# A change to a kernel

A Trainium2 kernel in raw Bass. Each change is traced through the code before it is run; then its result is given, and at the end why.

## The inputs

From the reference program:

~~~python
kernel_name = 'mk_gps_d2_gnn_r16_dc8b11'
~~~

The reference program's inputs, by name, type and shape:

~~~text
x: float32 [6250, 256]
src: int32 [106250]
dst: int32 [106250]
edge_attr_4: float32 [106250, 4]
edge_attr_8: float32 [106250, 8]
node_vec1: float32 [6250, 1]
L0_gnn_W: float32 [256, 256]
L0_gnn_att_src: float32 [4, 64]
L0_gnn_att_dst: float32 [4, 64]
L0_gnn_bias: float32 [256]
L0_mix_w_qkv: float32 [256, 768]
L0_mix_b_qkv: float32 [768]
L0_mix_kln_g: float32 [32]
L0_mix_kln_b: float32 [32]
L0_mix_vln_g: float32 [32]
L0_mix_vln_b: float32 [32]
L0_mix_w1: float32 [256, 256]
L0_mix_b1: float32 [256]
L0_mix_w2: float32 [256, 256]
L0_mix_b2: float32 [256]
L0_ffn_Wr: float32 [256, 8]
L0_ffn_br: float32 [8]
L0_ffn_W1: float32 [8, 256, 512]
L0_ffn_b1: float32 [8, 512]
L0_ffn_W2: float32 [8, 512, 256]
L0_ffn_b2: float32 [8, 256]
L0_ffn_gamma: float32 [256]
L0_ffn_beta: float32 [256]
L1_gnn_sc_w0: float32 [64, 64]
L1_gnn_sc_w1: float32 [64, 64]
L1_gnn_lin1_w0: float32 [64, 64]
L1_gnn_lin1_w1: float32 [64, 64]
L1_gnn_fc_w1: float32 [8, 64]
L1_gnn_fc_w2: float32 [64, 256]
L1_gnn_lin2_w00: float32 [64, 64]
L1_gnn_lin2_w01: float32 [64, 64]
L1_gnn_lin2_w10: float32 [64, 64]
L1_gnn_lin2_w11: float32 [64, 64]
L1_mix_Wqkv: float32 [1536, 256]
L1_mix_Wout: float32 [256, 512]
L1_mix_bout: float32 [256]
L1_ffn_attention_mask: float32 [8, 1, 1, 256]
L1_ffn_wr: float32 [256, 1]
L1_ffn_br: float32 [1]
L1_ffn_w1: float32 [256, 1024]
L1_ffn_b1: float32 [1024]
L1_ffn_w2: float32 [1024, 256]
L1_ffn_b2: float32 [256]
~~~

## The kernel

This version passes the check below. Parts that the changes do not touch are left out, as marked.

~~~python
from contextlib import ExitStack, contextmanager
import concourse.bass as bass
from concourse import mybir
F32 = mybir.dt.float32
I32 = mybir.dt.int32
BF16 = mybir.dt.bfloat16
U32 = mybir.dt.uint32
U16 = mybir.dt.uint16
ALU = mybir.AluOpType
ACT = mybir.ActivationFunctionType
AX = mybir.AxisListType
N = 6250
C = 256
R = 125
TILES = N // R
CH = 2 * R
CHUNKS = N // CH
E = 106250
P = 128
# ... lines 20 to 29 left out
NB = 2
QB = FULL // NB
H0, D0 = 4, 64
# ... lines 33 to 42 left out
TAB0 = C + H0
# ... lines 44 to 52 left out
def sweep(eng, n, body, m=2, ahead=1):
    for u in range(m):
        body(u, u % m, u, u)
    blocks = (n - ahead - m) // m
    with eng.Fori(1, blocks + 1) as k:
        for r in range(m):
            body(k * m + r, r, m, m * blocks + m - 1)
    for u in range(m + m * blocks, n):
        body(u, u % m, u, u)
# ... lines 62 to 88 left out
def hold(eng, sem, value):
    eng.wait_ge(sem, value)
    eng.nop(nofuse=True)
# ... lines 92 to 104 left out
        last = nc.vector.tensor_scalar(xn[:, t, :], x[:, t, :], rn[:, t, 0:1], rn[:, t, 1:2], ALU.mult, ALU.add)
    return last
def front0(env, acc, den, iota, adst_all):
    nc, a, sem, ident, ones, stats = (env[k] for k in ("nc", "a", "sem", "ident", "ones", "stats"))
# ... lines 109 to 111 left out
    with ExitStack() as ctx:
        sb = lambda n, s, d=F32: ctx.enter_context(nc.sbuf_tensor("f0_" + n, s, d))
        pb = lambda n, s: ctx.enter_context(nc.psum_tensor("f0_" + n, s, F32))
# ... lines 115 to 118 left out
        xt = sb("xt", [R, 4, 2, C])
# ... lines 120 to 122 left out
        xnT = sb("xnT", [128, 4, 2, CH])
# ... lines 124 to 132 left out
        pT, pH, pX = pb("pT", [128, 2, 512]), pb("pH", [128, 2, 512]), pb("pX", [P, NB, 512])
# ... lines 134 to 138 left out
        s_var, s_rstd, s_rn, s_xn, s_T, s_xnT, s_h, s_hrow = (
# ... lines 140 to 142 left out
        with nc.Block() as block:
            @block.sync
            def _(sp):
                def load(u, s):
                    rows_dma(sp, xt[:, s, :, :], x_v[u], s_x[s])
# ... lines 148 to 151 left out
                def store(u, s):
                    sp.wait_ge(s_xnT, u + 1)
                    sp.dma_start(env["xnT_d"][0][:, :, bass.ds(u * CH, CH)], xnT[:, s, :, :]).then_inc(s_sx[s], 16)
                    sp.wait_ge(s_hrow, 2 * u + 2)
                    rows_dma(sp, tab_v[u], hrow[:, s, :, 0:TAB0], s_st[s])
                def step(u, s, lo, hi):
                    if lo >= 4:
                        sp.wait_ge(s_xn, u - 3)
                    load(u, s)
                    if lo == 3:
                        edges(0, "dst", s_dst)
                        sp.dma_start(tailM[:, :], a["dst"][FULL * GE:E].rearrange("(o e) -> o e", o=1)).then_inc(s_dst, 16)
                    if lo == 5:
                        edges(1, "src", s_src)
                    if lo >= 5:
                        store(u - 5, (s - 5) % 4)
# ... lines 168 to 183 left out
                def step(u, s, lo, hi):
                    hold(pool, s_var, u + 1)
                    nc.gpsimd.tensor_tensor(out=rn[:, s % 2, :, 0], in0=ve[:, s % 2, :], in1=mhalf[:, :], op=ALU.pow)\
                      .then_inc(s_rstd, 1)
                    if hi < 12 or lo == CHUNKS - 1:
                        n = min(lo, 12)
                        end = NPAD if n == 12 else n * ZC + ZC
                        nc.gpsimd.memset(acc[:, :, n * ZC:end], 0.0)
                        nc.gpsimd.memset(den[:, n * ZC:end], 0.0)
# ... lines 193 to 270 left out
            def _(act):
# ... lines 272 to 285 left out
                def normalize(u, s, lo):
# ... lines 287 to 289 left out
                    for t in range(2):
                        last = nc.scalar.activation(xn[:, s % 2, t, :], xt[:, s, t, :], ACT.Identity,
                                                    bias=rn[:, s % 2, t, 1:2], scale=rn[:, s % 2, t, 0:1])
                    last.then_inc(s_xn, 1)
                def turn(u, s, lo):
                    if lo >= 4:
                        hold(act, s_sx[s], (u // 4) * 16)
                    hold(act, s_T, u + 1)
                    nc.scalar.copy(xnT[:, s, :, :], pT[:, s % 2, 0:2 * CH].rearrange("p (k n) -> p k n", k=2))\
                      .then_inc(s_xnT, 1)
# ... lines 300 to 389 left out
def edges0(env, acc, den, pI, adst_all):
    nc, a, sem, ident, ones = (env[k] for k in ("nc", "a", "sem", "ident", "ones"))
    srcI, baseI, g0, g0b = env["srcI"], env["baseI"], env["g0"], env["g0b"]
# ... lines 393 to 395 left out
    with ExitStack() as ctx:
        sb = lambda n, s, d=F32: ctx.enter_context(nc.sbuf_tensor("e0_" + n, s, d))
        pb = lambda n, s: ctx.enter_context(nc.psum_tensor("e0_" + n, s, F32))
# ... lines 399 to 413 left out
        pT = pb("pT", [128, 1024])
        pE = pb("pE", [P, 512])
        pU = pb("pU", [128, 2, 512])
# ... lines 417 to 421 left out
        s_ix, s_oh, s_T, s_ohT, s_E, s_lg, s_ed, s_p, s_ohp, s_acc, s_add = (
# ... lines 423 to 440 left out
        s_blank, s_zd, s_ew, s_kw, s_wo, s_t1, s_tc1 = (
            sem("ahead_" + n) for n in ("blank", "zeros", "weights", "key_weights", "out_weights", "turned", "copied"))
        s_td1 = [sem(f"ahead_stored{i}") for i in range(2)]
        s_am, s_amT, s_am1, s_amr, s_amrc, s_amb, s_dt, s_zp, s_gb, s_ad = (
            sem("tab_" + n) for n in ("max", "T", "max1", "row", "row_copied", "broadcast", "ready", "pad", "self", "store"))
        def one_pass():
            with nc.Block() as block:
                @block.gpsimd
                def _(pool):
                    def step(g, s, lo, hi, k):
                        hold(pool, s_ix, g + 1)
                        for j in range(GT):
                            nc.gpsimd.indirect_dma_start(
                                out=rows[:, s, j, :], out_offset=None, in_=env["tab0"],
                                in_offset=bass.IndirectOffsetOnAxis(ap=ix[:, s, j:j + 1], axis=0))\
                              .then_inc(s_gat[s], 16)
                    blocks(pool, step)
                @block.sync
                def _(sp):
# ... lines 460 to 478 left out
                    def fold_weights():
                        sp.dma_start(w1[:, :, :], a["L0_mix_w1"].rearrange("(k p) n -> p k n", p=128)).then_inc(s_ew, 16)
                        sp.dma_start(b1c[:, :], a["L0_mix_b1"].rearrange("(k p) -> p k", p=128)).then_inc(s_ew, 16)
                        sp.dma_start(gk[:, 0, :], a["L0_mix_kln_g"].rearrange("(o d) -> o d", o=1).broadcast_to([128, HD]))\
                          .then_inc(s_ew, 16)
                        sp.dma_start(gk[:, 1, :], a["L0_mix_kln_b"].rearrange("(o d) -> o d", o=1).broadcast_to([128, HD]))\
                          .then_inc(s_ew, 16)
                        for h in range(4):
                            for i, n in enumerate(("L0_mix_vln_g", "L0_mix_vln_b")):
                                sp.dma_start(gv[HD * h:HD * (h + 1), i:i + 1], a[n].rearrange("(d o) -> d o", o=1))\
                                  .then_inc(s_ew, 16)
                    def query_biases():
                        bq = a["L0_mix_b_qkv"].rearrange("(h s d o) -> h s d o", s=3, d=HD, o=1)
                        for h in range(8):
                            sp.dma_start(bqc[HD * (h % 4):HD * (h % 4 + 1), h // 4:h // 4 + 1], bq[h, 0]).then_inc(s_ew, 16)
                    def edge_mlp():
                        sp.wait_ge(s_zd, 16)
                        for j in range(T1):
                            sp.dma_start(env["ew1_d"][8 * j:8 * j + 8, j // 2, 64 * (j % 2):64 * (j % 2) + 64],
                                         a["L1_gnn_fc_w1"]).then_inc(s_ew, 16)
                        for r in range(2):
                            for i, b in enumerate((0, 3, 2, 1)):
                                sp.dma_start(env["ew2_d"][64 * r:64 * r + 64, 64 * i:64 * i + 64],
                                             a["L1_gnn_fc_w2"][:, 64 * b:64 * b + 64]).then_inc(s_ew, 16)
# ... lines 503 to 510 stand in the diff
                        sp.dma_start(gam[0:R, 0, :], row_bc(a["L0_ffn_gamma"], R)).then_inc(s_ew, 16)
                        sp.dma_start(gam[0:R, 1, :], row_bc(a["L0_ffn_beta"], R)).then_inc(s_ew, 16)
                    def ahead(lo, hi):
                        if lo == SLOTS - 1:
                            blanks()
                            turned_ahead()
                        if lo == LATE:
# ... lines 518 to 524 left out
                        if lo == GROUPS - 1:
                            for i in range(2):
                                sp.wait_ge(s_td1[i], 48)
                            sp.wait_ge(s_ew, 16 * (12 + 8 + T1 + 8 + 7))
# ... lines 529 to 541 left out
                def _(act):
                    def stage(g, s, lo):
                        if lo >= SLOTS:
                            hold(act, s_acc, g - SLOTS + 1)
                        nc.scalar.copy(ix[:, s, :], srcI[:, bass.ds(g * GT, GT)]).then_inc(s_ix, 1)
                    def turn(g, s, lo):
                        if lo >= 2:
                            hold(act, s_E, g - 1)
                        hold(act, s_T, g + 1)
                        nc.scalar.copy(ohT[:, s % 2, :, :],
                                       pT[0:W, 0:P * GT].rearrange("p (j e) -> p j e", e=P))\
                          .then_inc(s_ohT, 1)
                    def store_turned(n):
                        b, k = n // 2, n % 2
                        to = (env["wkv1_d"][:, k, 512 * b:512 * b + 512] if n < 4 else
                              env["woT1_d"][:, 2 * k:2 * k + 2, :].rearrange("p k c -> p (k c)"))
                        act.wait_ge(s_tc1, n + 1)
                        act.dma_start(to, turned1[:, n % 2, :]).then_inc(s_td1[n % 2], 16)
                        if n == 1:
                            act.dma_start(wk1[:, 0, :].rearrange("p (k f) -> p k f", k=2),
                                          a["L1_mix_Wout"].rearrange("(k p) f -> p k f", p=128)).then_inc(s_wo, 16)
                    def step(g, s, lo, hi, k):
# ... lines 564 to 577 left out
                        nc.scalar.activation(p[:, s % 3, :, 0:H0], ee[:, 2 + s % 2, :, :], ACT.Exp).then_inc(s_p, 1)
# ... lines 579 to 742 left out
                def _(pe):
                    def turn(g, s, lo):
                        if lo >= 1:
                            pe.wait_ge(s_ohT, g)
                        hold(pe, s_oh, g + 1)
                        for j in range(GT):
                            last = nc.tensor.transpose(pT[0:W, P * j:P * (j + 1)], oh[:, s, j, :], ident[:, :])
                        last.then_inc(s_T, 1)
# ... lines 751 to 759 left out
                    def sums(g, s, lo):
# ... lines 761 to 763 left out
                        for j in range(GT):
                            for k in range(2):
                                nc.tensor.matmul(pU[:, s % 2, 2 * W * k:2 * W * (k + 1)], rows[:, s, j, 128 * k:128 * k + 128],
                                                 ohp[:, s % 3, j, 2 * k:2 * k + 2, :], start=j + k == 0, stop=j == GT - 1,
                                                 skip_group_check=True)
# ... lines 769 to 807 left out
                            nc.tensor.matmul(pS[:, 0:260], env["zeros"][0:1, :],
                                             env["zeros"][0:1, 0:65].unsqueeze(1).broadcast_to([1, 4, 65]), start=True,
                                             stop=False, skip_group_check=True).then_inc(s_kv, 1)
                            nc.tensor.matmul(pKV[:, :], env["zeros"][0:1, :],
                                             env["zeros"][0:1, :].unsqueeze(1).broadcast_to([1, 4, 128]), start=True,
                                             stop=True).then_inc(s_kv, 1)
# ... lines 814 to 861 left out
        with nc.Block() as block:
# ... lines 863 to 900 left out
            def _(v):
# ... lines 902 to 908 left out
                for g in range(2):
                    last = nc.vector.tensor_scalar(kdiag[:, g, :], ident[:, :], ksum[:, g:g + 1], None, ALU.mult)
# ... lines 911 to 939 left out
                nc.vector.tensor_copy(m1[:, :, :], pU[:, :, 0:C]).then_inc(s_f["mc"], 1)
                v.wait_ge(s_f["g"], 1)
                nc.vector.tensor_tensor(out=g0[:, :, :], in0=pG[:, :, 0:C], in1=w1[:, :, :], op=ALU.add)
                nc.vector.tensor_tensor(out=g0b[:, :], in0=pQ[:, 0, 0:2], in1=b1c[:, :], op=ALU.add)
                v.drain()
def row_bc(ap, parts):
    return ap.rearrange("(o n) -> o n", o=1).broadcast_to([parts, ap.shape[0]])
def back0(env, acc, den):
    nc, a, sem, ident, ones, stats = (env[k] for k in ("nc", "a", "sem", "ident", "ones", "stats"))
    cv = env["chunk_view"]
    g0, g0b, pself = env["g0"], env["g0b"], env["pself"]
    x_v, tab_v, x1_v = cv(env["x_in"]), cv(env["tab0"]), cv(env["x_d"][0])
    with ExitStack() as ctx:
# ... lines 953 to 964 stand in the diff
        ya = sb("ya", [R, 2, C])
        yb = sb("yb", [R, 2, C])
        xx = sb("xx", [R, 2, 2, C])
        x1 = sb("x1", [R, 2, 2, C])
        xn1 = sb("xn1", [R, 2, 2, C])
# ... lines 970 to 980 stand in the diff
            sem("b0_" + n) for n in ("sums", "U", "H", "gelu", "O", "x1", "var", "rstd", "scales", "xn1", "T", "xT", "den",
                                     "read", "xsum", "xscale", "xx"))
        with nc.Block() as block:
            @block.sync
            def _(sp):
                def load(u, s):
                    rows_dma(sp, xt[:, s, :, :], x_v[u], s_ld[s])
                    rows_dma(sp, ht[:, s, :, :], tab_v[u], s_ld[s])
                    sp.dma_start(xnT[:, s, :, :], env["xnT_d"][0][:, :, bass.ds(u * CH, CH)]).then_inc(s_ld[s], 16)
# ... lines 990 to 1008 stand in the diff
                    sp.wait_ge(s_sx[i], 16 * n)
            @block.scalar
            def _(act):
                def pick(u, s, lo):
                    if lo >= 2:
# ... lines 1014 to 1031 stand in the diff
                                                    bias=rn[:, s, t, 1:2], scale=rn[:, s, t, 0:1])
                    last.then_inc(s_xn1, 1)
# ... lines 1034 to 1063 stand in the diff
                pool.drain()
                def step(u, s, lo, hi):
                    hold(pool, s_var, u + 1)
                    nc.gpsimd.tensor_tensor(out=rn[:, s, :, 0], in0=ve[:, :], in1=mhalf[:, :], op=ALU.pow)\
                      .then_inc(s_rstd, 1)
                sweep(pool, CHUNKS, step)
            @block.vector
            def _(v):
                def scales(u, s, lo):
# ... lines 1073 to 1101 stand in the diff
                    nc.vector.tensor_tensor(out=yb[:, :, :], in0=ya[:, :, :],
                                            in1=pU[:, s, :].rearrange("p (t c) -> p t c", t=2), op=ALU.add)
                    v.drain().then_inc(s_rd, 1)
                    if lo >= 1:
                        finish(u - 1, 1 - s)
                    nc.vector.tensor_tensor(
                        out=ya[:, :, :].rearrange("p t (h c) -> p t h c", h=H0),
                        in0=yb[:, :, :].rearrange("p t (h c) -> p t h c", h=H0),
                        in1=dn[:, :, :].unsqueeze(3).broadcast_to([R, 2, H0, D0]), op=ALU.mult)
                    v.drain()
                    v.wait_ge(s_xx, u + 1)
                    nc.vector.tensor_tensor(out=yb[:, :, :], in0=ya[:, :, :], in1=xx[:, s, :, :], op=ALU.add)
                    v.drain()
                    v.wait_ge(s_O, u + 1)
                    if lo >= 2:
                        v.wait_ge(s_xn1, u - 1)
                        v.wait_ge(s_st[s], (u // 2) * 32)
                    nc.vector.tensor_tensor(out=x1[:, s, :, :], in0=yb[:, :, :],
# ... lines 1120 to 1134 stand in the diff
                    for t in range(2):
# ... lines 1136 to 1154 stand in the diff
                    if lo >= 1:
                        pe.wait_ge(s_xT, u)
                    for k in range(2):
                        for t in range(2):
# ... lines 1159 to 1192 stand in the diff
    x1_v, x2_v = cv(env["x_d"][0]), cv(env["x_d"][1])
    NF = 2 * F0 // 128
    with ExitStack() as ctx:
        sb = lambda n, s, d=F32: ctx.enter_context(nc.sbuf_tensor("m_" + n, s, d))
        pb = lambda n, s: ctx.enter_context(nc.psum_tensor("m_" + n, s, F32))
        w1 = sb("w1", [128, 2, 2, F0])
        w2 = sb("w2", [128, NF, C])
        b1 = sb("b1", [128, NF])
# ... lines 1201 to 1206 left out
        xnT = sb("xnT", [128, 4, 2, CH])
# ... lines 1208 to 1217 left out
        xT = sb("xT", [128, 2, 2, CH])
        pH, pO, pT = pb("pH", [128, NF // 2, 512]), pb("pO", [R, 512]), pb("pT", [128, 512])
# ... lines 1220 to 1229 left out
        lin, trow, bout = env["g0"][:, :, 0:128], sb("trow", [R, 2, 2, C]), sb("bout", [R, C])
# ... lines 1231 to 1245 left out
        s_ld = [sem(f"m_load{i}") for i in range(4)]
        s_st = [sem("m_store0"), sem("m_store1")]
        s_sx = [sem("m_storeT0"), sem("m_storeT1")]
        s_H, s_g, s_O, s_Or, s_x2, s_var, s_rstd, s_xn2, s_T, s_xT = (
            sem("m_" + n) for n in ("H", "gelu", "O", "Oread", "x2", "var", "rstd", "xn2", "T", "xT"))
        with nc.Block() as block:
            @block.sync
            def _(sp):
                def load(u, s):
                    rows_dma(sp, x1[:, s, :, :], x1_v[u], s_ld[s])
                    sp.dma_start(xnT[:, s, :, :], env["xnT_d"][1][:, :, bass.ds(u * CH, CH)]).then_inc(s_ld[s], 16)
# ... lines 1257 to 1300 left out
                def store(u, s):
                    sp.wait_ge(s_x2, u + 1)
                    rows_dma(sp, x2_v[u], xo[:, s, :, :], s_st[s])
                    sp.wait_ge(s_xT, u + 1)
                    sp.dma_start(env["xnT_d"][2][:, :, bass.ds(u * CH, CH)], xT[:, s, :, :]).then_inc(s_sx[s], 16)
# ... lines 1306 to 1336 left out
            def _(act):
# ... lines 1338 to 1348 left out
                def turn(u, s, lo):
                    if lo >= 2:
                        hold(act, s_sx[s], (u // 2) * 16)
                        hold(act, s_Y, u - 1)
                    hold(act, s_T, u + 1)
                    nc.scalar.copy(xT[:, s, :, :], pT[:, 0:2 * CH].rearrange("p (k n) -> p k n", k=2)).then_inc(s_xT, 1)
                def step(u, s, lo, hi):
                    if lo >= 2:
                        hold(act, s_O, u - 1)
                    for f in range(NF):
                        if f % 2 == 0:
                            hold(act, s_H, NF // 2 * u + f // 2 + 1)
                        x = nc.scalar.activation(hT[:, s % 2, f, :], pH[:, f // 2, (f % 2) * CH:(f % 2 + 1) * CH], ACT.Gelu,
                                                 bias=b1[:, f:f + 1])
# ... lines 1363 to 1543 left out
                    last = nc.tensor.matmul(pO[0:1, 0:E8], env["x1sum"][:, k:k + 1], wr[:, k, :], start=k == 0, stop=k == 1)
# ... lines 1545 to 1584 left out
                def turn(u, s, lo):
                    pe.wait_ge(s_xn2, u + 1)
                    if lo >= 1:
                        pe.wait_ge(s_xT, u)
                    for k in range(2):
                        for t in range(2):
                            last = nc.tensor.transpose(pT[:, k * CH + t * R:k * CH + t * R + R],
                                                       xn2[:, s, t, 128 * k:128 * k + 128], ident[0:R, 0:R])
                    last.then_inc(s_T, 1)
# ... lines 1594 to 1624 left out
def edges1(env, z):
    nc, a, sem, ident = (env[k] for k in ("nc", "a", "sem", "ident"))
    srcI, baseI = env["srcI"], env["baseI"]
    PAIRS = T1 // 2
# ... lines 1629 to 1631 left out
        sb = lambda n, s, d=F32: ctx.enter_context(nc.sbuf_tensor("e1_" + n, s, d))
        pb = lambda n, s: ctx.enter_context(nc.psum_tensor("e1_" + n, s, F32))
# ... lines 1634 to 1638 left out
        w1, w2 = env["e1_w1"], env["e1_w2"]
# ... lines 1640 to 1649 left out
        pH = pb("pH", [128, 512])
        pT = pH[0:8 * T1, P * PAIRS:P * (PAIRS + 1)]
        pW, pU, pKV, pS = pb("pW", [P, 4, 512]), pb("pU", [128, 512]), pb("pKV", [128, 512]), pb("pS", [128, 512])
# ... lines 1653 to 1660 left out
        s_ix, s_T, s_esT, s_F, s_h, s_W, s_msg, s_eq, s_oh, s_acc, s_us, s_flip, s_add = (
            sem("e1_" + n) for n in ("ix", "T", "esT", "F", "silu", "W", "msg", "equal", "oh", "acc", "copied", "flip",
                                     "added"))
# ... lines 1664 to 1686 left out
                    def step(g, r, lo, hi, c):
                        hold(pool, s_ix, g + 1)
                        for j in range(T1):
                            nc.gpsimd.indirect_dma_start(
                                out=rows[:, r % PER, j, :], out_offset=None, in_=env["tab1"],
                                in_offset=bass.IndirectOffsetOnAxis(ap=ix[:, r % PER, j:j + 1], axis=0))\
                              .then_inc(s_gat[r % PER], 16)
# ... lines 1694 to 1878 left out
                    def front(g, s, lo, c):
                        if lo >= 1:
                            pe.wait_ge(s_h, g)
                        hold(pe, s_es[s], (c + 1) * 32)
                        nc.tensor.transpose(pT, es[:, s, :, :].rearrange("p j f -> p (j f)"), ident[:, :])\
                          .then_inc(s_T, 1)
# ... lines 1885 to 1965 left out
                            nc.tensor.matmul(pS[:, :], env["zeros"][0:1, :],
                                             env["zeros"][0:1, :].unsqueeze(1).broadcast_to([1, 4, 128]), start=True, stop=False,
                                             skip_group_check=True)
# ... lines 1969 to 2000 left out
    nc, a, sem, ident, stats, attr = (env[k] for k in ("nc", "a", "sem", "ident", "stats", "attr"))
# ... lines 2002 to 2005 left out
        sb = lambda n, s, d=F32: ctx.enter_context(nc.sbuf_tensor("b1_" + n, s, d))
        pb = lambda n, s: ctx.enter_context(nc.psum_tensor("b1_" + n, s, F32))
        sc_w, lin2, wr, br = (env["b1_" + n] for n in ("sc", "lin2", "wr", "br"))
        xt = sb("xt", [R, 3, 2, C])
        xnT = sb("xnT", [128, 3, 2, CH])
# ... lines 2011 to 2020 left out
        s_ld = [sem(f"b1_load{i}") for i in range(3)]
# ... lines 2022 to 2027 left out
                def load(u, s):
                    rows_dma(sp, xt[:, s, :, :], x2_v[u], s_ld[s])
                    sp.dma_start(xnT[:, s, :, :], env["xnT_d"][2][:, :, bass.ds(u * CH, CH)]).then_inc(s_ld[s], 16)
                def store(u, s):
                    sp.wait_ge(s_y, u + 1)
                    rows_dma(sp, out_v[u], yy[:, s, :, :], s_st[s])
                    sp.wait_ge(s_w, u + 1)
                    rows_dma(sp, xn_v[u], xn[:, s, :, :], s_st[s])
                def step(u, r, lo, hi):
                    if lo >= 3:
                        sp.wait_ge(s_x3, u - 2)
                        sp.wait_ge(s_A, u - 2)
                    load(u, r % 3)
                    if lo >= 3:
                        store(u - 3, (r + 1) % 2)
# ... lines 2043 to 2051 left out
                def step(u, s, lo, hi):
                    hold(pool, s_var, u + 1)
                    nc.gpsimd.tensor_tensor(out=rn[:, s, 0, :], in0=ve[:, :], in1=mhalf[:, :], op=ALU.pow)\
                      .then_inc(s_rstd, 1)
# ... lines 2056 to 2058 left out
                def pick(u, s, lo):
                    if lo >= 2:
                        hold(act, s_A, u - 1)
                    nc.scalar.copy(zs[:, s, :, :], z[:, :, bass.ds(u * CH, CH)]).then_inc(s_zs, 1)
# ... lines 2063 to 2086 left out
                def step(u, r, lo, hi):
                    s = r % 2
                    if lo == 0:
                        pick(0, 0, 0)
                    if hi <= CHUNKS - 2:
                        pick(u + 1, 1 - s, lo + 1)
                    gated(u, s, lo)
                    if lo >= 1:
                        normalize(u - 1, 1 - s, lo - 1)
                    if lo == CHUNKS - 1:
                        normalize(u, s, lo)
# ... lines 2098 to 2143 left out
                            nc.tensor.matmul(pB[:, s, t * C:t * C + C], xnT[:, q, k, tt], env["g0"][:, k, :],
                                             start=k == 0, stop=k == 1)
# ... lines 2146 to 2160 left out
                def step(u, r, lo, hi):
                    products(u, r, lo)
                sweep(pe, CHUNKS, step, 6)
def ffn1(env):
    nc, a, sem, ident, ones, wsel = (env[k] for k in ("nc", "a", "sem", "ident", "ones", "wsel"))
    NF = F1 // 128
# ... lines 2167 to 2174 left out
    with ExitStack() as ctx:
        sb = lambda n, s, d=F32: ctx.enter_context(nc.sbuf_tensor("o_" + n, s, d))
        pb = lambda n, s: ctx.enter_context(nc.psum_tensor("o_" + n, s, F32))
        w1 = sb("w1", [128, 2, F1])
        w2 = sb("w2", [128, NF, C])
        b1 = sb("b1", [128, NF])
        b2 = sb("b2", [R, C])
        onesB, before, beforeB = sb("onesB", [R, R], BF16), sb("before", [R, R]), sb("beforeB", [R, R], BF16)
# ... lines 2183 to 2195 left out
        both = sb("both", [R, 2, TILES], BF16)
# ... lines 2197 to 2213 left out
        xnT = sb("xnT", [128, 2, 2, CH])
# ... lines 2215 to 2218 left out
        pH, pO, pS = pb("pH", [128, NF // 2, 512]), pb("pO", [R, 2, 512]), pb("pS", [128, 512])
        pT = pb("pT", [128, 512])
# ... lines 2221 to 2224 left out
        s_T, s_xT, s_H, s_g, s_O, s_y, s_o = (sem("o_" + n) for n in ("T", "xT", "H", "gelu", "O", "y", "out"))
# ... lines 2226 to 2333 left out
        with nc.Block() as block:
# ... lines 2335 to 2395 left out
            def _(act):
# ... lines 2397 to 2404 left out
                def inputs(u):
                    if u >= 2:
                        act.wait_ge(s_H, (u - 1) * (NF // 2))
                    act.wait_ge(s_T, u + 1)
                    n = R * tiles(u)
                    nc.scalar.copy(xnT[:, u % 2, :, 0:n],
                                   pT[:, 0:2 * CH].rearrange("p (k n) -> p k n", k=2)[:, :, 0:n]).then_inc(s_xT, 1)
# ... lines 2412 to 2426 left out
            def _(pe):
# ... lines 2428 to 2437 left out
                nc.tensor.matmul(pS[0:R, 0:2 * TILES], totb[:, :], triB[:, 0:2 * TILES], start=False, stop=True,
                                 skip_group_check=True)
# ... lines 2440 to 2451 left out
                def turn(u):
                    if u >= 1:
                        pe.wait_ge(s_xT, u)
                    pe.wait_ge(s_xg[u % 2], 16 * sum(tiles(i) for i in range(u % 2, u + 1, 2)))
                    for k in range(2):
                        for t in range(tiles(u)):
                            last = nc.tensor.transpose(pT[:, k * CH + t * R:k * CH + t * R + R],
                                                       xg[:, u % 4, t, 128 * k:128 * k + 128], ident[0:R, 0:R])
                    last.then_inc(s_T, 1)
                def hidden(u):
                    pe.wait_ge(s_xT, u + 1)
                    n = R * tiles(u)
                    for f in range(NF):
                        if f % 2 == 0 and u >= 1:
                            pe.wait_ge(s_g, NF // 2 * (u - 1) + f // 2 + 1)
# ... lines 2467 to 2470 left out
                        if f % 2:
                            last.then_inc(s_H, 1)
# ... lines 2473 to 2475 left out
                for u in range(UNITS):
# ... lines 2477 to 2480 left out
                    for t in range(tiles(u)):
                        for f in range(NF):
                            if t == 0 and f % 2 == 0:
                                pe.wait_ge(s_g, NF // 2 * u + f // 2 + 1)
# ... lines 2485 to 2488 left out
                    last.then_inc(s_O, 1)
            @block.vector
            def _(v):
                select(v)
                v.wait_ge(s_w, 64)
                for u in range(UNITS):
# ... lines 2495 to 2498 left out
                    v.wait_ge(s_O, u + 1)
# ... lines 2500 to 2515 left out
def phase(env):
    nc, used = env["nc"], []
    with ExitStack() as ctx:
        def sem(name):
            used.append(ctx.enter_context(nc.semaphore(name)))
            return used[-1]
        env["sem"] = sem
# ... lines 2523 to 2528 left out
def gps_kernel(nc, a, out):
# ... lines 2530 to 2533 left out
    with nc.allow_non_contiguous_dma(reason="bias columns and rows of a strided weight"), ExitStack() as ctx:
        sb = lambda n, s, d=F32: ctx.enter_context(nc.sbuf_tensor(n, s, d))
        env = dict(
            nc=nc, a=a, chunk_view=chunk_view, x_in=a["x"], out=out,
            tab0=dram("tab0", (N, TAB0)),
            dst_tab=dram("dst_tab", (NPAD, 24), BF16),
            tab1=dram("tab1", (N, C)),
            xnT_d=[dram(f"xnT{i}", (128, 2, N)) for i in range(3)],
# ... lines 2542 to 2546 left out
            ident=sb("ident", [128, 128]), ones=sb("ones", [128, 128]), zeros=sb("zeros", [1, 128]),
# ... lines 2548 to 2550 left out
            g0=sb("mix0_g", [128, 2, C]), g0b=sb("mix0_b", [128, 2]),
            pself=sb("pself", [R, TILES, H0]),
            x1sum=sb("x1sum", [128, 2]), wsel=sb("wsel", [R, TILES]),
# ... lines 2554 to 2557 left out
        env["s_rows"] = [ctx.enter_context(nc.semaphore(f"edge_rows{i}")) for i in range(SLOTS)]
        ident, ones, zeros = env["ident"], env["ones"], env["zeros"]
        with phase(env):
            s_zero = env["sem"]("const_zeroed")
            with nc.Block() as block:
                @block.gpsimd
                def _(pool):
                    nc.gpsimd.memset(ident[:, :], 0.0).then_inc(s_zero, 1)
                    nc.gpsimd.memset(ones[:, :], 1.0)
                    nc.gpsimd.memset(zeros[:, :], 0.0)
                    pool.wait_ge(s_zero, 1)
                    nc.gpsimd.affine_select(out=ident[:, :], in_=ident[:, :], compare_op=ALU.not_equal, fill=1.0,
                                            base=0, pattern=[[-1, 128]], channel_multiplier=1)
                    pool.drain()
        with ExitStack() as first:
# ... lines 2573 to 2579 stand in the diff
                edges0(env, acc, den, pI, adst_all)
            with phase(env):
                back0(env, acc, den)
        with ExitStack() as second:
            z = second.enter_context(nc.sbuf_tensor("sum1", [128, 4, NPAD], F32))
            for name, shape in (("b1_sc", [128, 2, 128]), ("b1_lin2", [128, 2, 64]), ("b1_br", [R, 1]),
                                ("e1_w1", [8 * T1, T1 // 2, 128]), ("e1_w2", [128, C])):
                env[name] = second.enter_context(nc.sbuf_tensor(name, shape, F32))
# ... lines 2588 to 2597 left out
def kernel(**inputs):
# ... lines 2599 to 2603 left out
    for name, value in inputs.items():
# ... lines 2605 to 2613 left out
~~~

## The check

Each version is built for the chip and then run in the instruction-level simulator with its race detector on. The run must end, and the outputs must be finite and agree with the reference within bounds. A version can fail by a data race, a semaphore race, a deadlock, NaN or inf, wrong values, a read of memory that it has not written, or a refusal by the build. The simulator fills memory that was never written with NaN and refuses most reads of bytes that still belong to an earlier tile.

## Change 1, to the kernel above

~~~diff
--- before.py
+++ after.py
@@ -503,8 +503,8 @@
                     def next_stages():
                         w2, crow = env["b0_w2"], env["b0_crow"]
                         sp.dma_start(w2[:, :, :], a["L0_mix_w2"].rearrange("(k p) n -> p k n", p=128)).then_inc(s_ew, 16)
-                        sp.dma_start(crow[:, 2, :], row_bc(a["L0_gnn_bias"], 1)).then_inc(s_ew, 16)
-                        sp.dma_start(crow[:, 3, :], row_bc(a["L0_mix_b2"], 1)).then_inc(s_ew, 16)
+                        sp.dma_start(crow[:, 2, :], row_bc(a["L0_gnn_bias"], 3)).then_inc(s_ew, 16)
+                        sp.dma_start(crow[:, 3, :], row_bc(a["L0_mix_b2"], 3)).then_inc(s_ew, 16)
                         wr, br, gam = env["m_wr"], env["m_br"], env["m_gam"]
                         sp.dma_start(wr[:, :, :], a["L0_ffn_Wr"].rearrange("(k p) n -> p k n", p=128)).then_inc(s_ew, 16)
                         sp.dma_start(br[:, :], row_bc(a["L0_ffn_br"], 1)).then_inc(s_ew, 16)
@@ -953,12 +953,12 @@
         sb = lambda n, s, d=F32: ctx.enter_context(nc.sbuf_tensor("b0_" + n, s, d))
         pb = lambda n, s: ctx.enter_context(nc.psum_tensor("b0_" + n, s, F32))
         w2, crow = env["b0_w2"], env["b0_crow"]
-        xt = sb("xt", [R, 2, 2, C])
-        ht = sb("ht", [R, 2, 2, TAB0])
-        xnT = sb("xnT", [128, 2, 2, CH])
+        xt = sb("xt", [R, 4, 2, C])
+        ht = sb("ht", [R, 4, 2, TAB0])
+        xnT = sb("xnT", [128, 4, 2, CH])
         us = sb("us", [128, 2, 2, CH])
         ds_ = sb("ds", [H0, 2, CH])
-        gT = sb("gT", [128, 2, CH])
+        gT = sb("gT", [128, 2, 2, CH])
         dn = sb("dn", [R, 2, H0])
         sc_all = sb("sc_all", [R, TILES, 2])
         sc = sb("sc", [R, 2, 2, 2])
@@ -970,11 +970,12 @@
         bn, mv, ve, rn, mhalf = (sb("bn", [R, 2, 6]), sb("mv", [R, 2, 2, 2]), sb("ve", [R, 2]), sb("rn", [R, 2, 2, 2]),
                                  sb("mhalf", [R, 2]))
         xT = sb("xT", [128, 2, 2, CH])
-        pU, pN, pH, pO, pT = (pb("pU", [R, 2, 512]), pb("pN", [R, 512]), pb("pH", [128, 512]), pb("pO", [R, 2, 512]),
+        pU, pN, pH, pO, pT = (pb("pU", [R, 2, 512]), pb("pN", [R, 512]), pb("pH", [128, 2, 512]), pb("pO", [R, 2, 512]),
                               pb("pT", [128, 512]))
-        pSum = pb("pSum", [128, 512])
+        cpart, crow3, ones3 = sb("cpart", [3, 3, C], BF16), sb("crow3", [3, 2, C], BF16), sb("ones3", [3, R], BF16)
+        xsum = sb("xsum", [128, 2, 2])
         s_z = sem("b0_consts")
-        s_ld = [sem("b0_load0"), sem("b0_load1")]
+        s_ld = [sem(f"b0_load{i}") for i in range(4)]
         s_st = [sem("b0_store0"), sem("b0_store1")]
         s_sx = [sem("b0_storeT0"), sem("b0_storeT1")]
         s_us, s_U, s_H, s_g, s_O, s_x1, s_var, s_rstd, s_rn, s_xn1, s_T, s_xT, s_dn, s_rd, s_sum, s_sc, s_xx = (
@@ -990,19 +991,22 @@
                 def store(u, s):
                     sp.wait_ge(s_x1, u + 1)
                     rows_dma(sp, x1_v[u], x1[:, s, :, :], s_st[s])
+                def store_turned(u, s):
                     sp.wait_ge(s_xT, u + 1)
                     sp.dma_start(env["xnT_d"][1][:, :, bass.ds(u * CH, CH)], xT[:, s, :, :]).then_inc(s_sx[s], 16)
                 def step(u, s, lo, hi):
-                    if lo >= 2:
-                        sp.wait_ge(s_xx, u - 1)
-                        sp.wait_ge(s_rd, u - 1)
-                        sp.wait_ge(s_H, u - 1)
-                    load(u, s % 2)
-                    if lo >= 3:
-                        store(u - 3, (s + 1) % 2)
+                    if lo >= 4:
+                        sp.wait_ge(s_xx, u - 3)
+                        sp.wait_ge(s_rd, u - 3)
+                        sp.wait_ge(s_H, u - 3)
+                    load(u, s)
+                    if lo >= 4:
+                        store(u - 4, s % 2)
+                        store_turned(u - 4, s % 2)
                 sweep(sp, CHUNKS, step, 4)
-                for u in range(CHUNKS - 3, CHUNKS):
+                for u in range(CHUNKS - 4, CHUNKS):
                     store(u, u % 2)
+                    store_turned(u, u % 2)
                 for i in range(2):
                     n = (CHUNKS + 1 - i) // 2
                     sp.wait_ge(s_st[i], 32 * n)
@@ -1014,18 +1018,26 @@
                         hold(act, s_U, u - 1)
                     nc.scalar.copy(us[:, s, :, :], acc[:, :, bass.ds(u * CH, CH)])
                     nc.scalar.copy(ds_[:, s, :], den[:, bass.ds(u * CH, CH)]).then_inc(s_us, 1)
-                def inputs(u, s, lo):
-                    hold(act, s_ld[s], (u // 2 + 1) * 80)
+                def gelu(u, s, lo):
+                    if lo >= 2:
+                        hold(act, s_O, u - 1)
+                    hold(act, s_H, u + 1)
+                    for f in range(2):
+                        last = nc.scalar.activation(gT[:, s, f, :], pH[:, s, f * CH:(f + 1) * CH], ACT.Gelu,
+                                                    bias=g0b[:, f:f + 1])
+                    last.then_inc(s_g, 1)
+                def inputs(u, q, s, lo):
+                    hold(act, s_ld[q], (u // 4 + 1) * 80)
                     if lo >= 2:
                         hold(act, s_x1, u - 1)
                     hold(act, s_sc, u + 1)
                     for t in range(2):
-                        last = nc.scalar.activation(xx[:, s, t, :], xt[:, s, t, :], ACT.Identity,
+                        last = nc.scalar.activation(xx[:, s, t, :], xt[:, q, t, :], ACT.Identity,
                                                     bias=sc[:, s, t, 1:2], scale=sc[:, s, t, 0:1])
                     last.then_inc(s_xx, 1)
                 def normalize(u, s, lo):
                     if lo >= 2:
-                        hold(act, s_sum, u - 1)
+                        hold(act, s_T, u - 1)
                     hold(act, s_rn, u + 1)
                     for t in range(2):
                         last = nc.scalar.activation(xn1[:, s, t, :], x1[:, s, t, :], ACT.Identity,
@@ -1034,30 +1046,33 @@
                 def turn(u, s, lo):
                     if lo >= 2:
                         hold(act, s_sx[s], (u // 2) * 16)
+                        hold(act, s_sum, u - 1)
                     hold(act, s_T, u + 1)
-                    nc.scalar.copy(xT[:, s, :, :], pT[:, 0:2 * CH].rearrange("p (k n) -> p k n", k=2)).then_inc(s_xT, 1)
-                def step(u, s, lo, hi):
+                    for k in range(2):
+                        last = nc.scalar.activation(xT[:, s, k, :], pT[:, k * CH:k * CH + CH], ACT.Copy,
+                                                    accum_out=xsum[:, s, k:k + 1])
+                    last.then_inc(s_xT, 1)
+                def step(u, r, lo, hi):
+                    s, n = r % 2, (r + 1) % 4
                     if lo == 0:
-                        pick(0, 0, 0)
-                        inputs(0, 0, 0)
+                        for i in range(2):
+                            pick(i, i, i)
+                        gelu(0, 0, 0)
+                        inputs(0, 0, 0, 0)
+                    if lo >= 2:
+                        turn(u - 2, s, lo - 2)
+                    if hi <= CHUNKS - 3:
+                        pick(u + 2, s, lo + 2)
                     if hi <= CHUNKS - 2:
-                        pick(u + 1, 1 - s, lo + 1)
-                    if lo >= 1:
-                        hold(act, s_O, u)
-                    hold(act, s_H, u + 1)
-                    for f in range(2):
-                        last = nc.scalar.activation(gT[:, f, :], pH[:, f * CH:(f + 1) * CH], ACT.Gelu, bias=g0b[:, f:f + 1])
-                    last.then_inc(s_g, 1)
+                        gelu(u + 1, 1 - s, lo + 1)
+                        inputs(u + 1, n, 1 - s, lo + 1)
                     if lo >= 1:
                         normalize(u - 1, 1 - s, lo - 1)
-                    if hi <= CHUNKS - 2:
-                        inputs(u + 1, 1 - s, lo + 1)
-                    if lo >= 1:
-                        turn(u - 1, 1 - s, lo - 1)
                     if lo == CHUNKS - 1:
+                        turn(u - 1, 1 - s, lo)
                         normalize(u, s, lo)
                         turn(u, s, lo)
-                sweep(act, CHUNKS, step)
+                sweep(act, CHUNKS, step, 4, 2)
             @block.gpsimd
             def _(pool):
                 nc.gpsimd.memset(mhalf[:, :], -0.5)
@@ -1073,29 +1088,52 @@
                     if lo >= 2:
                         v.wait_ge(s_xx, u - 1)
                     nc.vector.tensor_copy(sc[:, s, :, :], sc_all[:, bass.ds(u * 2, 2), :]).then_inc(s_sc, 1)
+                def summed(u, s):
+                    v.wait_ge(s_xT, u + 1)
+                    nc.vector.tensor_tensor(out=env["x1sum"][:, :], in0=env["x1sum"][:, :], in1=xsum[:, s, :], op=ALU.add)\
+                      .then_inc(s_sum, 1)
                 def finish(u, s):
                     v.wait_ge(s_rstd, u + 1)
                     nc.vector.scalar_tensor_tensor(out=rn[:, s, :, 1], in0=mv[:, s, :, 0], scalar=-1.0,
                                                    in1=rn[:, s, :, 0], op0=ALU.mult, op1=ALU.mult).then_inc(s_rn, 1)
                     v.drain()
                     nc.vector.tensor_copy(stats[:, bass.ds(u * 2, 2), :], rn[:, s, :, :])
-                def step(u, s, lo, hi):
+                def step(u, q, lo, hi):
+                    s = q % 2
                     if lo == 0:
                         nc.vector.tensor_scalar(sc_all[:, :, 0], stats[:, :, 0], 1.0, None, ALU.add)
                         nc.vector.tensor_copy(sc_all[:, :, 1], stats[:, :, 1])
+                        v.drain()
+                        scales(0, 0, 0)
+                        nc.vector.tensor_copy(ones3[:, :], ones[0:3, 0:R])
+                        nc.vector.memset(env["x1sum"][:, :], 0.0)
+                        nc.vector.tensor_tensor(out=crow[:, 0, :], in0=crow[:, 2, :], in1=crow[:, 3, :], op=ALU.add)
+                        v.drain()
+                        for i in range(3):
+                            nc.vector.tensor_copy(cpart[:, i, :], crow[:, i, :])
+                            v.drain()
+                            if i < 2:
+                                nc.vector.tensor_tensor(out=crow[:, i + 1, :], in0=crow[:, i, :], in1=cpart[:, i, :],
+                                                        op=ALU.subtract)
+                                v.drain()
+                        nc.vector.tensor_scalar(crow[:, 3, :], cpart[:, 0, :], ident[0:3, 0:1], None, ALU.mult)
+                        v.drain()
+                        nc.vector.scalar_tensor_tensor(out=crow[:, 0, :], in0=cpart[:, 1, :], scalar=ident[0:3, 1:2],
+                                                       in1=crow[:, 3, :], op0=ALU.mult, op1=ALU.add)
+                        v.drain()
                         for t in range(2):
-                            nc.vector.tensor_tensor(out=crow[:, t, :], in0=crow[:, 2, :], in1=crow[:, 3, :], op=ALU.add)
+                            nc.vector.scalar_tensor_tensor(out=crow3[:, t, :], in0=cpart[:, 2, :], scalar=ident[0:3, 2:3],
+                                                           in1=crow[:, 0, :], op0=ALU.mult, op1=ALU.add)
                         v.drain().then_inc(s_z, 1)
-                        scales(0, 0, 0)
                     if hi <= CHUNKS - 2:
                         scales(u + 1, 1 - s, lo + 1)
-                    v.wait_ge(s_ld[s], (u // 2 + 1) * 80)
+                    v.wait_ge(s_ld[q], (u // 4 + 1) * 80)
                     v.wait_ge(s_U, u + 1)
-                    nc.vector.tensor_tensor(out=dn[:, :, :], in0=pN[:, 0:2 * H0].rearrange("p (t h) -> p t h", t=2),
+                    nc.vector.tensor_tensor(out=dn[:, :, :], in0=pN[:, 2 * H0 * s:2 * H0 * s + 2 * H0].rearrange("p (t h) -> p t h", t=2),
                                             in1=pself[:, bass.ds(u * 2, 2), :], op=ALU.add).then_inc(s_dn, 1)
                     nc.vector.tensor_tensor(
                         out=ya[:, :, :].rearrange("p t (h c) -> p t h c", h=H0),
-                        in0=ht[:, s, :, 0:C].rearrange("p t (h c) -> p t h c", h=H0),
+                        in0=ht[:, q, :, 0:C].rearrange("p t (h c) -> p t h c", h=H0),
                         in1=pself[:, bass.ds(u * 2, 2), :].unsqueeze(3).broadcast_to([R, 2, H0, D0]), op=ALU.mult)
                     v.drain()
                     nc.vector.reciprocal(dn[:, :, :], dn[:, :, :])
@@ -1120,15 +1158,19 @@
                                             in1=pO[:, s, :].rearrange("p (t c) -> p t c", t=2), op=ALU.add)
                     v.drain().then_inc(s_x1, 1)
                     ln_stats(nc, v, x1[:, s, :, :], bn, mv[:, s, :, :], ve, s_var)
+                    if lo >= 2:
+                        summed(u - 2, s)
                     if lo == CHUNKS - 1:
                         finish(u, s)
-                        v.wait_ge(s_sum, CHUNKS)
-                        nc.vector.tensor_copy(env["x1sum"][:, :], pSum[:, 0:2])
                         v.drain()
-                sweep(v, CHUNKS, step)
+                        summed(u - 1, 1 - s)
+                        v.drain()
+                        summed(u, s)
+                        v.drain()
+                sweep(v, CHUNKS, step, 4)
             @block.tensor
             def _(pe):
-                def front(u, s, lo):
+                def front(u, q, s, lo):
                     pe.wait_ge(s_us, u + 1)
                     if lo >= 2:
                         pe.wait_ge(s_rd, u - 1)
@@ -1136,19 +1178,19 @@
                         for k in range(2):
                             nc.tensor.transpose(pU[:, s, t * C + 128 * k:t * C + 128 * k + 128],
                                                 us[:, s, k, t * R:t * R + R], ident[:, :])
-                    if lo >= 1:
-                        hold(pe, s_dn, u)
+                    if lo >= 2:
+                        hold(pe, s_dn, u - 1)
                     for t in range(2):
-                        last = nc.tensor.transpose(pN[:, t * H0:t * H0 + H0], ds_[:, s, t * R:t * R + R],
-                                                   ident[0:H0, 0:H0])
+                        n = H0 * (2 * s + t)
+                        last = nc.tensor.transpose(pN[:, n:n + H0], ds_[:, s, t * R:t * R + R], ident[0:H0, 0:H0])
                     last.then_inc(s_U, 1)
-                    pe.wait_ge(s_ld[s], (u // 2 + 1) * 80)
-                    if lo >= 1:
-                        pe.wait_ge(s_g, u)
+                    pe.wait_ge(s_ld[q], (u // 4 + 1) * 80)
+                    if lo >= 2:
+                        pe.wait_ge(s_g, u - 1)
                     for f in range(2):
                         for k in range(2):
-                            last = nc.tensor.matmul(pH[:, f * CH:(f + 1) * CH], g0[:, k, 128 * f:128 * f + 128],
-                                                    xnT[:, s, k, :], start=k == 0, stop=k == 1)
+                            last = nc.tensor.matmul(pH[:, s, f * CH:(f + 1) * CH], g0[:, k, 128 * f:128 * f + 128],
+                                                    xnT[:, q, k, :], start=k == 0, stop=k == 1)
                     last.then_inc(s_H, 1)
                 def turn(u, s, lo):
                     pe.wait_ge(s_xn1, u + 1)
@@ -1159,34 +1201,29 @@
                             last = nc.tensor.transpose(pT[:, k * CH + t * R:k * CH + t * R + R],
                                                        xn1[:, s, t, 128 * k:128 * k + 128], ident[0:R, 0:R])
                     last.then_inc(s_T, 1)
-                    for k in range(2):
-                        for t in range(2):
-                            last = nc.tensor.matmul(pSum[:, k:k + 1], xn1[:, s, t, 128 * k:128 * k + 128], ones[0:R, 0:1],
-                                                    start=False, stop=False, skip_group_check=True)
-                    last.then_inc(s_sum, 1)
-                def step(u, s, lo, hi):
+                def step(u, r, lo, hi):
+                    s = r % 2
                     if lo == 0:
-                        front(0, 0, 0)
+                        front(0, 0, 0, 0)
+                    if hi <= CHUNKS - 2:
+                        front(u + 1, (r + 1) % 4, 1 - s, lo + 1)
+                    if lo == 0:
                         pe.wait_ge(s_z, 1)
                     if lo >= 2:
                         pe.wait_ge(s_x1, u - 1)
-                    nc.tensor.matmul(pO[:, s, :], ones[0:1, 0:R], crow[:, 0:2, :].rearrange("o t c -> o (t c)"), start=True,
+                    nc.tensor.matmul(pO[:, s, :], ones3[:, :], crow3[:, :, :].rearrange("o t c -> o (t c)"), start=True,
                                      stop=False, skip_group_check=True)
                     pe.wait_ge(s_g, u + 1)
                     for t in range(2):
                         for f in range(2):
-                            last = nc.tensor.matmul(pO[:, s, t * C:(t + 1) * C], gT[:, f, t * R:t * R + R], w2[:, f, :],
+                            last = nc.tensor.matmul(pO[:, s, t * C:(t + 1) * C], gT[:, s, f, t * R:t * R + R], w2[:, f, :],
                                                     start=False, stop=t == 1 and f == 1, skip_group_check=True)
                     last.then_inc(s_O, 1)
-                    if hi <= CHUNKS - 2:
-                        front(u + 1, 1 - s, lo + 1)
                     if lo >= 1:
                         turn(u - 1, 1 - s, lo - 1)
                     if lo == CHUNKS - 1:
                         turn(u, s, lo)
-                nc.tensor.matmul(pSum[:, 0:2], env["zeros"][0:1, 0:128], env["zeros"][0:1, 0:2], start=True, stop=False,
-                                 skip_group_check=True)
-                sweep(pe, CHUNKS, step)
+                sweep(pe, CHUNKS, step, 4)
 def ffn0(env, z):
     nc, a, sem, ident, ones, stats = (env[k] for k in ("nc", "a", "sem", "ident", "ones", "stats"))
     cv = env["chunk_view"]
@@ -2573,7 +2610,7 @@
             acc = first.enter_context(nc.sbuf_tensor("sum0", [128, 2, NPAD], F32))
             den = first.enter_context(nc.sbuf_tensor("den0", [H0, NPAD], F32))
             env["b0_w2"] = first.enter_context(nc.sbuf_tensor("b0_w2", [128, 2, C], F32))
-            env["b0_crow"] = first.enter_context(nc.sbuf_tensor("b0_crow", [1, 4, C], F32))
+            env["b0_crow"] = first.enter_context(nc.sbuf_tensor("b0_crow", [3, 4, C], F32))
             with phase(env), nc.psum_tensor("window0", [P, 512], F32) as pI, \
                     nc.sbuf_tensor("dst_logits", [R, TILES, 8], F32) as adst_all:
                 front0(env, acc, den, pI[:, 0:W], adst_all)
~~~

### Trace

1. Hunks in order.
- H1: `crow` rows 2 and 3 are loaded on 3 partitions; the `s_ew` count is unchanged.
- H2: `xt`, `ht`, `xnT` get 4 slots, `gT` 2 slots.
- H3: `pH` gets 2 banks; `pSum` goes; new `cpart`, `crow3`, `ones3`, `xsum`; four `s_ld`.
- H4 (SP): loads wait at u-3; stores lag by 4.
- H5 (ACT): `gelu` split off; `inputs` takes slot q; `normalize` waits on `s_T`.
- H6 (ACT): `turn` uses Copy with `accum_out=xsum`; step reordered; sweep(4, 2).
- H7 (DVE): `summed`; bf16 split of the bias; `pN` read at `2*H0*s`.
- H8 (DVE): `summed` calls; sweep m=4.
- H9 (PE): `pN` columns `H0*(2*s+t)`; `s_dn` and `s_g` waits become u-1 from lo>=2; `pH[:, s]`.
- H10 (PE): `pSum` matmuls removed; `front(u+1)` moves ahead of the `pO` group; bf16 bias matmul.
- H11: `b0_crow` becomes [3,4,C].

2. Space. PSUM: pU 2 + pN 1 + pH 2 + pO 2 + pT 1 = 8 banks; `pI` is released before `back0`. It fits exactly. SBUF grows by xt 4096 + ht 4160 + xnT 4000 + gT 2000 + about 2800 bytes. The total cannot be formed, since NPAD is left out.

3. Sweeps, CHUNKS=25. With m=4, ahead=1: blocks=(25-1-4)//4=5, loop u=4..23 with lo=4, hi=23, tail u=24. With ahead=2: blocks=4, loop u=4..19 with hi=19, tail 20..24. ACT `pick(u+2)` needs hi<=22, so the last is pick(24) at u=22. PE `front(u+1)` runs to front(24) at u=23. Slot r equals u%4 throughout. Do the `lo` guards change inside the loop? ACT passes lo-2=2 and lo-1=3 there, both >=2, so all waits are on.

4. Load counts. The passing code used 80 per load: two `rows_dma` at 32 each (as `32 * n` on `s_st` shows) plus 16. For u=5, q=1: (5//4+1)*80=160, the second load of slot 1. Can load(u) overwrite a live slot? It waits on `s_xx`, `s_rd`, `s_H` >= u-3, meaning chunk u-4 has finished with xt, ht and xnT. Every waiter on the earlier value of `s_ld[q]` has therefore passed before the next increments are issued.

5. Deadlock? SP step u: load(u), then store(u-4), store_turned(u-4). DVE step u waits `s_st[s] >= (u//2)*32`, which is store(u-2), issued in SP step u+2. That step needs `s_xx`, `s_rd`, `s_H` >= u-1 (chunk u-2) and the earlier store_turned(u-3), i.e. ACT turn(u-3) in ACT step u-1. That turn needs `s_sx` from store_turned(u-5), `s_sum >= u-4` (summed(u-5), DVE step u-3) and PE turn(u-3), all behind DVE step u. DVE summed(u-2) needs ACT turn(u-2), the first thing in ACT step u; ACT step u-1 ends on normalize(u-2), needing finish(u-2) from DVE step u-1. Satisfied. Tail: store(22) for DVE step 24 follows store_turned(21), turn(21) in ACT step 23. turn(23) needs store_turned(21); turn(24) needs `s_sx[0] >= 192`, store_turned(22), and `s_sum >= 23`, summed(22) in DVE step 24 before the tail. No cycle shows.

6. `pN`, one bank, [R,512]. Writer: PE `transpose(pN[:, n:n + H0], ...)`, columns 0..7 for s=0 and 8..15 for s=1. Reader: DVE `tensor_tensor(out=dn, in0=pN[:, 2*H0*s:...])`, incrementing `s_dn` to u+1. The old wait `hold(pe, s_dn, u)` kept every write behind the previous read. The new wait is `hold(pe, s_dn, u - 1)` from lo>=2. Is front(u+1)'s write ordered against DVE's read of chunk u?
- u=0: PE step 0 runs front(0), whose last `pN` transpose raises `s_U` to 1 and frees the DVE read of columns 0..7. PE then does the pH matmuls and goes into front(1) with lo=1. Its only wait before the `pN` transposes is `s_us >= 2`, from pick(1), which ACT issues at the start with no link to DVE. So the write of columns 8..15 is unordered with the read of columns 0..7.
- Middle, front(11): waits `s_rd >= 10` and `s_dn >= 10` cover chunk 9 only; `s_us >= 12` is pick(11), which waits on `s_U >= 10` in ACT step 9. ACT's earlier waits (`s_sc >= 10` for inputs(9), from DVE step 8) precede the DVE read of chunk 10. That read is unordered with the write.
- front(24) against read 23: the same.
The Trainium skill, PSUM — Partial Sum Buffer, states that a TensorE write and a VectorE read in one bank and quadrant collide even at disjoint columns, and that PSUM must be guarded by bank. Both use partitions 0..124. This is a bank conflict from the first trip.

7. `pH` and `gT`. front(u) writes bank s after `s_g >= u-1`, gelu(u-2) having read that bank; gelu(u-1) reads the other bank. gelu(u) overwrites `gT[:, s]` after `s_O >= u-1`. In each f, `start=k == 0` clears the bank's bits after the prior group has ended, leaving data intact. Closed. `pU` slots are separate banks under `s_rd >= u-1`.

8. `pT`, `xsum`, `x1sum`. PE turn(u) waits `s_xT >= u`, after both ACT copies of chunk u-1. `xsum[:, s]` is rewritten after `s_sum >= u-1`; summed(u) reads it after `s_xT >= u+1`. `x1sum` is zeroed in DVE step 0 before a drain; successive `summed` calls have drains between them. The removed `s_sum` wait in `normalize` guarded `xn1` against the removed matmuls; `s_T >= u-1` now covers the transposes. The ScalarE page says an ACTIVATE can give an accumulator output; whether the builder takes it with Copy is not printed.

9. Bias split. crow0=b, cpart0=hi, crow1=b-hi, cpart1=mid, crow2=rest, cpart2=lo. Identity columns select hi, mid, lo on partitions 0, 1, 2; each dependent op has a drain before it. `ones3` and `crow3` are written before `v.drain().then_inc(s_z, 1)`, and PE waits `s_z >= 1` before the first `pO` matmul. Both operands are bf16, K=3, N=512, one bank. The sum restores b. `scales(0)` now follows a drain on `sc_all`.

10. Weighing. Counts, slots and values hold, and no deadlock appears. The one fault is `pN`: the loosened `s_dn` wait lets PE write the same bank that DVE reads, with no ordering on any trip, first at front(1) against the read of chunk 0. A build refusal over SBUF space or the Copy accumulator cannot be shown from the printed lines. The forecast is a data race as a PSUM bank conflict; a pass would need the detector to go by address alone.

Verdict before the run: it fails with a data race (chance of passing: 24 in 100).

### Result

The version failed with a data race.

~~~text
PsumBankConflict: PSUM bank conflict (core 0): DVE READ(b0_pN) and the earlier PE WRITE(b0_pN) both use PSUM bank 2, partitions 0-31, and nothing orders them: the earlier instruction is PE instruction #4826 and engine DVE is only synchronized with PE instructions through #4816.
Prior Instruction I-6603 :  PE Matmult out=[dt.float32@b0_pN_set+12:[[512, 125], [1, 4]]] in=[dt.float32@ident_set:[[128, 4], [1, 4]], dt.float32@b0_ds_set+375:[[500, 4], [1, 125]]] start_tensor_calc=True stop_tensor_calc=True is_transpose=True tile_size=(32, 128) tile_position=(0, 0)  update:S[b0_U]++1
Current Instruction I-6158 : DVE TensorTensor wait:S[b0_U]>=1 out=[dt.float32@b0_dn_set:[[8, 125], [1, 8]]] in=[dt.float32@b0_pN_set:[[512, 125], [1, 8]], dt.float32@pself_set:[[200, 125], [1, 8]]] op=AluOpType.add  update:S[b0_den]++1
~~~

## Trying a fix

Step 6 found this fault. I-6603 is the last `pN` transpose of `front(1)`, writing columns 12..15 of PSUM bank 2. I-6158 is chunk 0's `dn` read of columns 0..7, synchronized only through PE #4816, not #4826. PE needs `s_dn >= u` before writing.

~~~diff
--- before.py
+++ after.py
@@ -1179,6 +1179,6 @@
                             nc.tensor.transpose(pU[:, s, t * C + 128 * k:t * C + 128 * k + 128],
                                                 us[:, s, k, t * R:t * R + R], ident[:, :])
-                    if lo >= 2:
-                        hold(pe, s_dn, u - 1)
+                    if lo >= 1:
+                        hold(pe, s_dn, u)
                     for t in range(2):
                         n = H0 * (2 * s + t)
~~~

`front(u)` now writes `pN` only after the `dn` read of chunk u-1, so the shared bank is closed with all eight banks kept. The new risk is a deadlock: PE step u waits on DVE step u's `dn` read, whose predecessors need only `s_O >= u` and earlier turns, issued in PE steps up to u-1. No cycle appears. A second fault, such as one in the accumulator output or the values, may still have been hidden; a pass is likely. Chance of passing: 87 in 100.

The patched version passed the check.

The run confirms the patch and that the longer wait closes no deadlock; it was not run on a chip. It cures the fault with the least order one bank allows. It gives up the trip of slack between `pN` writes and reads, and holds step u's `pO` group behind the `dn` read. The forecast's "need only `s_O >= u` and earlier turns" is false: `v.wait_ge(s_U, u + 1)`, the loads, and the waits on `s_xx` and `s_st` count too. None of them needs step u's `pO` group, so no cycle follows. No other place needs mending.

## Why change 1 failed

The rule that decides the case comes from the Trainium skill, PSUM — Partial Sum Buffer: two engines on one bank and quadrant must be ordered, even at disjoint columns. Before the change, `hold(pe, s_dn, u)` under `lo >= 1` kept each `pN` write behind the previous read. On a chip an overlap would raise a collision error and likely give wrong `dn` values (not run).

The trace in hindsight. Step 6 decided it and holds: it named the unordered pair before the run. Besides step 4, two steps leaned on unprinted matter: step 2 could not form the SBUF total without `NPAD`, and step 8 left open whether Copy takes `accum_out`. The version built and reached the simulator, which settles both doubts for the build. Step 4 took 80 per load from the passing code's constant, since `rows_dma` is left out. The patched version keeps the other waits of step 5, the accumulator output of step 8 and the bias split of step 9, and passed.

To carry over. When a PSUM buffer is double-buffered and the writer's wait is loosened by one trip, check that the two slots lie in different banks (or quadrants); column slots within one bank and quadrant still need each engine's access, read or write, ordered against every other engine's access there.
